# Residual matrix square roots by Newton-Schulz, then a low-mode spectral convolution

A Trainium2 kernel in Tile, and a series of changes to it. Each change is traced through the code, then its result is given.

Each image is cut into eight groups of four channels. `prep` takes group-norm statistics, `staged` scales a group, and `newton` runs five Newton-Schulz iterations as two `quartic` calls and a last step, with TensorE writing PSUM banks and ScalarE or VectorE emptying them. A round loop resumes up to `LANES` such generators in turn, and the groups of images 1 to 19 are "far": in `quartic` they transpose through VectorE and DRAM, and they also take slots from `early`, which `change` later replaces by `modes` and `inv`. `settle`, `forward` and `spectrum` store the sum in `mid` and form its 64 by 32 modes; `wide_products` or `small_products` apply the weights, and `inverse` adds the result to `mid`. Dependencies are derived from the tiles, slots are given at first write in code order per tag, and calls wrapped in `kept` are held in program order.

## The reference

~~~python
import numpy as np
import jax
import jax.numpy as jnp
def _softmax(x, axis=-1):
    return jax.nn.softmax(x, axis=axis)
def _gelu(x):
    return jax.nn.gelu(x, approximate=True)
def _silu(x):
    return jax.nn.silu(x)
def _sigmoid(x):
    return jax.nn.sigmoid(x)
def _layernorm(x, axis=-1, eps=1e-5):
    m = jnp.mean(x, axis=axis, keepdims=True)
    v = jnp.var(x, axis=axis, keepdims=True)
    return (x - m) / jnp.sqrt(v + eps)
def _scatter_add(tgt, idx, src, axis=0):
    return tgt.at[idx].add(src)
def _segment_sum(src, seg, n):
    return jax.ops.segment_sum(src, seg, n)
kernel_name = 'mk_conv_preact_d2_conv_nchw32_f4a4f8'
def setup_inputs(seed: int = 0):
    np.random.seed(seed)
    _w = jnp.asarray
    def _rec_inputs():
        import jax
        import jax.numpy as jnp
        _gk = jax.random.key(seed)
        x = 0.007807 + 0.1251 * jax.random.normal(jax.random.fold_in(_gk, 1), (32, 32, 128, 128), jnp.float32)
        return x
    x = _rec_inputs()
    def _L0_conv_setup():
        import jax, jax.numpy as jnp
        import numpy as np
        NUM_ITER = 5
        B_S, C, N_C = (32, 32, 128)
        key = jax.random.key(seed)
        X = jax.random.normal(key, (B_S, C, N_C, N_C), dtype=jnp.float32)
        A = jnp.einsum('bcij,bckj->bcik', X, X) / N_C
        A = A + 0.001 * jnp.eye(N_C, dtype=jnp.float32)
        return {'A': A}
    _L0_conv_all = _L0_conv_setup()
    _L0_conv_in = {k: v for k, v in _L0_conv_all.items() if k in ()}
    del _L0_conv_all
    def _L1_conv_setup():
        import jax, jax.numpy as jnp
        import numpy as np
        M1 = 32
        M2 = 32
        key = jax.random.key(seed)
        k1, k2, k3 = jax.random.split(key, 3)
        in_ch, out_ch = (32, 32)
        scale = 1.0 / (in_ch * out_ch)
        x = jax.random.normal(k1, (8, in_ch, 256, 256), dtype=jnp.float32)
        weights1 = scale * jax.random.uniform(k2, (in_ch, out_ch, M1, M2), dtype=jnp.float32)
        weights2 = scale * jax.random.uniform(k3, (in_ch, out_ch, M1, M2), dtype=jnp.float32)
        return {'x': x, 'weights1': weights1, 'weights2': weights2}
    _L1_conv_all = _L1_conv_setup()
    _L1_conv_in = {k: v for k, v in _L1_conv_all.items() if k in ('weights1', 'weights2', )}
    del _L1_conv_all
    return {
        "x": x,
        "L1_conv_weights1": _L1_conv_in["weights1"],
        "L1_conv_weights2": _L1_conv_in["weights2"],
    }
def reference(x, L1_conv_weights1, L1_conv_weights2):
    import jax
    import jax.numpy as jnp
    def _L0_conv_ref(A):
        import jax, jax.numpy as jnp
        import numpy as np
        NUM_ITER = 5
        B_S, C, N_C = (32, 32, 128)
        b_s, c, n_c, _ = A.shape
        A2 = A.reshape(b_s * c, n_c, n_c)
        normA = jnp.sqrt(jnp.sum(A2 * A2, axis=(1, 2)))
        Y = A2 / normA[:, None, None]
        I = jnp.eye(n_c, dtype=A.dtype)[None]
        Z = jnp.broadcast_to(I, A2.shape)
        for _ in range(NUM_ITER):
            T = 0.5 * (3.0 * I - jnp.matmul(Z, Y))
            Y = jnp.matmul(Y, T)
            Z = jnp.matmul(T, Z)
        sA = Y * jnp.sqrt(normA)[:, None, None]
        return sA.reshape(b_s, c, n_c, n_c)
    def _L1_conv_ref(x, weights1, weights2):
        import jax, jax.numpy as jnp
        import numpy as np
        M1 = 32
        M2 = 32
        B, Ci, H, W = x.shape
        Co = weights1.shape[1]
        x_dht = jnp.fft.fftn(x.astype(jnp.complex64), axes=(2, 3)).real
        top = jnp.einsum('bixy,ioxy->boxy', x_dht[:, :, :M1, :M2], weights1)
        bot = jnp.einsum('bixy,ioxy->boxy', x_dht[:, :, -M1:, :M2], weights2)
        out_dht = jnp.zeros((B, Co, H, W), dtype=x.dtype)
        out_dht = out_dht.at[:, :, :M1, :M2].set(top)
        out_dht = out_dht.at[:, :, -M1:, :M2].set(bot)
        y = jnp.fft.ifftn(out_dht.astype(jnp.complex64), axes=(2, 3)).real
        return y
    def _gn(v, G=16, eps=1e-5):
        B_, C_, H_, W_ = v.shape
        g = v.reshape(B_, G, C_ // G, H_, W_)
        m = jnp.mean(g, axis=(2, 3, 4), keepdims=True)
        s = jnp.var(g, axis=(2, 3, 4), keepdims=True)
        return ((g - m) / jnp.sqrt(s + eps)).reshape(v.shape)
    def _ln_c(v, eps=1e-6):
        m = jnp.mean(v, axis=1, keepdims=True)
        s = jnp.var(v, axis=1, keepdims=True)
        return (v - m) / jnp.sqrt(s + eps)
    def _ln_t(v, eps=1e-5):
        m = jnp.mean(v, axis=-1, keepdims=True)
        s = jnp.var(v, axis=-1, keepdims=True)
        return (v - m) / jnp.sqrt(s + eps)
    def _to_tokens(v):
        B_, C_, H_, W_ = v.shape
        return v.reshape(B_, C_, H_ * W_).transpose(0, 2, 1)
    def _from_tokens(t, like):
        B_, C_, H_, W_ = like.shape
        return t.transpose(0, 2, 1).reshape(B_, C_, H_, W_)
    x = x + _L0_conv_ref(_gn(x))
    x = x + _L1_conv_ref(_gn(x), L1_conv_weights1, L1_conv_weights2)
    return x
~~~

## The kernel

This version passes the check below.

~~~python
from contextlib import ExitStack
import concourse.bass as bass
import concourse.tile as tile
from concourse import mybir
from concourse.masks import make_identity
from concourse._compat import with_exitstack
F32 = mybir.dt.float32
AF = mybir.ActivationFunctionType
ALU = mybir.AluOpType
AX = mybir.AxisListType
PSUM = bass.MemoryType.PSUM
DRAM = bass.MemoryType.DRAM
P = 128
B = 32
C = 32
G = 16
LANES, LESS = 7, 4
FAR, NEAR = 20 / 7, 13 / 4
GROUPS = (21, 8, 3)
QA = 3 + 12 ** (1 / 3)
QR = 2 * QA - 9
QD = 39 / QA
EYE = 36 / 16
QS = EYE / QD
MS = -QA * QS
FIRST = GROUPS[0] - 1
NB = 8
EPS = 1e-5
K = 64
KK = 16
L = 32
T_FW = slice(0, 64)
T_FH = slice(64, 192)
T_IH = slice(192, 320)
T_IW = slice(320, 576)
T_COLS = 576
@with_exitstack
def conv_preact_kernel(
    ctx: ExitStack,
    tc: tile.TileContext,
    x: bass.AP,
    xt_in: bass.AP,
    wk: bass.AP,
    table: bass.AP,
    out: bass.AP,
):
    nc = tc.nc
    const = ctx.enter_context(tc.tile_pool(name="const", bufs=1))
    dram = ctx.enter_context(tc.tile_pool(name="dram", bufs=1, space=DRAM))
    tab = const.tile([P, T_COLS], F32, name="tab")
    nc.sync.dma_start(out=tab, in_=table)
    ident = const.tile([P, P], F32, name="ident")
    make_identity(nc, ident)
    eye1 = const.tile([P, 1, P], F32, name="eye")
    nc.vector.tensor_scalar_mul(eye1[:, 0, :], ident, EYE)
    eye = eye1.to_broadcast([P, 4, P])
    avg_mean = const.tile([P, P], F32, name="avg_mean")
    nc.vector.memset(avg_mean, -1.0 / 512)
    avg_v = const.tile([P, 1], F32, name="avg_v")
    nc.vector.memset(avg_v, 0.5 / (P * P))
    avg_0 = const.tile([P, 1], F32, name="avg_0")
    nc.vector.memset(avg_0, -P * P / 256)
    mid = [dram.tile([P, C, P], F32, name=f"mid{b}", tag=f"mid{b}") for b in range(B)]
    xs, od = [], []
    for i, n in enumerate(GROUPS):
        few = n <= NB
        shape = [KK // 2, P, n, 64] if few else [KK, P, B, 32]
        xs.append(dram.tile(shape, F32, name=f"xs{i}", tag=f"xs{i}"))
        shape = [KK, 4, 32, 8 * C] if few else [KK, 4, B, L * C]
        od.append(dram.tile(shape, F32, name=f"od{i}", tag=f"od{i}"))
    where = [(i, b) for i, n in enumerate(GROUPS) for b in range(n)]
    stp = ctx.enter_context(tc.tile_pool(name="stp", bufs=3))
    up = ctx.enter_context(tc.tile_pool(name="up", bufs=1))
    sp = ctx.enter_context(tc.tile_pool(name="sp", bufs=1))
    small = ctx.enter_context(tc.tile_pool(name="small", bufs=1))
    phase = ctx.enter_context(ExitStack())
    sets = phase.enter_context(tc.tile_pool(name="sets", bufs=1))
    ps8 = ctx.enter_context(tc.tile_pool(name="ps8", bufs=8, space=PSUM))
    first = ExitStack()
    early = first.enter_context(tc.tile_pool(name="early", bufs=1, side="right"))
    modes = inv = None
    diags, plain = [], []
    def change():
        nonlocal modes, inv, early
        first.close()
        early = None
        modes = ctx.enter_context(tc.tile_pool(name="modes", bufs=1, side="right"))
        inv = ctx.enter_context(tc.tile_pool(name="inv", bufs=1, side="right"))
        for i in range(2):
            diags.append(modes.tile([P, 2048], F32, name=f"diag{i}"))
            plain.append(modes.tile([P, 1024], F32, name=f"plain{i}"))
    tail = False
    def page(name):
        return modes.tile([P, 1024], F32, tag="page", name=name, bufs=3)
    def bank():
        return ps8.tile([P, 4, P], F32, tag="ps", name="ps")
    def root(v, n, tag, f=1.0):
        s0 = small.tile([P, n], F32, tag=f"{tag}_s0", name=f"{tag}_s0")
        nc.scalar.activation(s0, v, AF.Sqrt, scale=1.0 / (f * f))
        q = small.tile([P, n], F32, tag=f"{tag}_q", name=f"{tag}_q")
        nc.vector.reciprocal(q, s0)
        nc.vector.tensor_mul(q, q, v)
        nc.vector.scalar_tensor_tensor(q, q, 1.0 / (f * f), s0, ALU.mult, ALU.add)
        s = small.tile([P, n], F32, tag=f"{tag}_s", name=f"{tag}_s", bufs=2)
        nc.vector.tensor_scalar_mul(s, q, 0.5 * f)
        return s
    def moments(st, tag):
        per = st.shape[1] // G
        f = st.rearrange("p (g c) (e t) -> p g (c e) t", c=per, t=3)
        ms = small.tile([P, G], F32, tag=f"{tag}_ms", name=f"{tag}_ms")
        nc.vector.tensor_reduce(ms, f[:, :, :, 1], AX.X, ALU.add)
        yield
        pm = bank()[:, 0, 0:G]
        nc.tensor.matmul(pm, avg_mean, ms, start=True, stop=True)
        nm = small.tile([P, G], F32, tag=f"{tag}_nm", name=f"{tag}_nm", bufs=2)
        nc.vector.tensor_scalar_mul(nm, pm, 2 / per)
        d = small.tile([P, G, 2 * per], F32, tag=f"{tag}_d", name=f"{tag}_d")
        nc.vector.tensor_tensor(
            d, f[:, :, :, 1], nm[:, :, None].to_broadcast([P, G, 2 * per]), ALU.add
        )
        nc.vector.tensor_mul(d, d, d)
        nc.vector.scalar_tensor_tensor(d, d, 128.0 / per, f[:, :, :, 2], ALU.mult, ALU.add)
        return ms, nm, d
    kept = tc.keep_in_program_order
    def prep(b, made):
        st = small.tile([P, C, 6], F32, tag="a_st", name=f"a_st{b}", bufs=2)
        tiles = []
        def load(i):
            t = stp.tile([P, 4, P], F32, tag="xs", name=f"xs{b}_{i}")
            kept(nc.scalar.dma_start(out=t, in_=xt_in[b, :, 4 * i : 4 * i + 4, :]))
            tiles.append(t)
        for i in range(3):
            load(i)
        yield
        for i in range(C // 4):
            for c in range(4):
                nc.vector.bn_stats(st[:, 4 * i + c, :], tiles[i][:, c, :])
            yield
            if i + 3 < C // 4:
                load(i + 3)
        _, nm, d = yield from moments(st, "a")
        q = small.tile([P, C], F32, tag="a_qs", name=f"a_qs{b}")
        nc.vector.tensor_reduce(
            q, d.rearrange("p g (c e) -> p (g c) e", e=2), AX.X, ALU.add
        )
        yield
        pq = bank()[:, 0, 0:C]
        nc.tensor.matmul(pq, avg_mean, q, start=True, stop=True)
        v = small.tile([P, C + G], F32, tag="a_v", name=f"a_v{b}")
        nc.vector.tensor_scalar_mul(v[:, 0:C], pq, -512 / (P * P))
        yield
        vg = small.tile([P, G], F32, tag="a_vg", name=f"a_vg{b}")
        nc.vector.tensor_reduce(
            vg, v[:, 0:C].rearrange("p (g c) -> p g c", c=2), AX.X, ALU.add
        )
        nc.vector.tensor_scalar(v[:, C:], vg, 0.5, EPS, ALU.mult, ALU.add)
        s = root(v, C + G, "a_r")
        iv = small.tile([P, C + G], F32, tag="a_inv", name=f"a_inv{b}")
        nc.vector.reciprocal(iv, s)
        yield
        sc = small.tile([P, C], F32, tag="a_sc", name=f"a_sc{b}", bufs=2)
        nc.vector.tensor_scalar_mul(sc, iv[:, 0:C], MS / P)
        n = small.tile([P, G, 2], F32, tag="a_n", name=f"a_n{b}")
        nc.vector.tensor_tensor(
            n,
            s[:, 0:C].rearrange("p (g c) -> p g c", c=2),
            iv[:, C:, None].to_broadcast([P, G, 2]),
            ALU.mult,
        )
        nn = small.tile([P, C], F32, tag="a_nn", name=f"a_nn{b}")
        nc.vector.tensor_scalar_mul(
            nn, n.rearrange("p g c -> p (g c)"), P * (1.5 / EYE) ** 2
        )
        sn = root(nn, C, "a_t")
        scr = small.tile([P, C], F32, tag="a_scr", name=f"a_scr{b}", bufs=2)
        nc.vector.tensor_scalar_mul(scr, sc, QR * QS / MS)
        off = small.tile([P, G, 2], F32, tag="a_off", name=f"a_off{b}", bufs=2)
        nc.vector.tensor_tensor(
            off,
            scr.rearrange("p (g c) -> p g c", c=2),
            nm[:, :, None].to_broadcast([P, G, 2]),
            ALU.mult,
        )
        off = off.rearrange("p g c -> p (g c)")
        offm = small.tile([P, C], F32, tag="a_offm", name=f"a_offm{b}", bufs=2)
        nc.vector.tensor_scalar_mul(offm, off, MS / (QR * QS))
        made[b] = (nm, sc, offm, sn, scr, off)
        yield
    rooms = dict(b=(6, 2), xt=(10, 5), x=(4, 3), r=(4, 3), v=(3, 3), w=(3, 3), q=(3, 3), y=(4, 3))
    rooms.update(m=(3, 3), mb=(2, 1), t=(3, 2), y4=(2, 2), turn=(0, 3))
    turns = dict.fromkeys(rooms, 0)
    def four(tag, far):
        n, more = rooms[tag]
        if far:
            turns[tag] += 1
            if turns[tag] % (n + more) >= n:
                return early.tile([P, 4, P], F32, tag=tag + "_early", name=tag, bufs=more)
        return sets.tile([P, 4, P], F32, tag=tag, name=tag, bufs=n)
    def taken(ps, tag, far, f=1.0):
        t = four(tag, far)
        if f == 1.0:
            nc.scalar.copy(t, ps)
        else:
            nc.scalar.mul(t, ps, f)
        return t
    def plus(ps, f, t, tag, far):
        s = four(tag, far)
        nc.vector.scalar_tensor_tensor(s, ps, f, t, ALU.mult, ALU.add)
        return s
    def blocks(t):
        return t.rearrange("p c x -> p (c x)").rearrange("p (a c j) -> p a c j", a=4, c=4)
    def plus_eye(mb, far):
        r = four("r", far)
        if far:
            nc.gpsimd.tensor_tensor(
                blocks(r).rearrange("p a c j -> p c a j"),
                mb.rearrange("p c (a j) -> p c a j", a=4),
                eye.rearrange("p c (a j) -> p c a j", a=4),
                ALU.add,
            )
        else:
            nc.gpsimd.tensor_tensor(r, mb, eye, ALU.add)
        return r
    def products(lhsT, rhs):
        ps = bank()
        for j in range(4):
            nc.tensor.matmul(ps[:, j, :], lhsT[:, j], rhs[:, j], start=True, stop=True)
        return ps
    def transposed(t):
        ps = bank()
        for j in range(4):
            nc.tensor.transpose(ps[:, j, :], t[:, j, :], ident)
        return ps
    def is_far(b):
        return 0 < b < FIRST
    raw = {}
    def fetch(b, g):
        xt, t = four("xt", is_far(b)), four("b", is_far(b))
        kept(nc.scalar.dma_start(out=t, in_=x[b, :, 4 * g : 4 * g + 4, :]))
        kept(nc.scalar.dma_start(out=xt, in_=xt_in[b, :, 4 * g : 4 * g + 4, :]))
        raw[b, g] = xt, t
    norms = []
    def staged(b, g, nm, sc, offm, sn, scr, off):
        m = four("x", is_far(b))
        xt, mb = raw.pop((b, g))
        def on_scalar(t, x, offset, scale, c):
            c = slice(c, c + 1)
            kept(
                nc.scalar.activation(t, x, AF.Identity, bias=offset[:, c], scale=scale[:, c])
            )
        for j in range(4):
            c = 4 * g + j
            if j < 2 or not is_far(b):
                kept(
                    nc.gpsimd.tensor_scalar(
                        m[:, j, :],
                        xt[:, j, :],
                        nm[:, c // 2 : c // 2 + 1],
                        sc[:, c : c + 1],
                        ALU.add,
                        ALU.mult,
                    )
                )
            else:
                on_scalar(m[:, j, :], xt[:, j, :], offm, sc, c)
            on_scalar(mb[:, j, :], mb[:, j, :], off, scr, c)
            yield
        ready.append((xt, m, mb, plus_eye(mb, is_far(b))))
        yield
    def quartic(m, mb, r, far):
        v = plus(products(mb, m), -1 / (QA * QR * QS), m, "v", far)
        if far:
            t = four("turn", far)
            nc.vector.transpose(blocks(t), v.rearrange("p c (b i) -> p b c i", b=4))
            held = dram.tile([P, 512], F32, name="turn", tag="turn", bufs=8)
            kept(nc.sync.dma_start(out=held, in_=t.rearrange("p c x -> p (c x)")))
            yield
            w = four("w", far)
            wb = blocks(w).rearrange("p a c j -> p a (c j)")
            for b in range(4):
                rows = slice(32 * b, 32 * b + 32)
                src = held[:, P * b : P * b + P].rearrange("(a i) x -> i a x", a=4)
                kept(nc.sync.dma_start(out=wb[rows], in_=src))
            yield
            yield
            nc.gpsimd.tensor_tensor(w, w, r, ALU.add)
            w = blocks(w).rearrange("p a c j -> p c a j")
        else:
            yield
            w = plus(transposed(v), 1.0, r, "w", far)
        yield
        q = plus(products(v, w), 1 / (16 * QS * QS), eye, "q", far)
        yield
        if far:
            yield
        return q
    def newton(g, sn, xt, m, mb, r, far):
        q = yield from quartic(m, mb, r, far)
        y = taken(products(q, m), "y", far, 1 / MS)
        yield
        m = taken(products(q, y), "m", far, MS)
        yield
        mb = taken(transposed(m), "mb", far, QR * QS / MS)
        r = plus_eye(mb, far)
        yield
        q = yield from quartic(m, mb, r, far)
        pw, py = products(q, m), products(q, y)
        w, y = taken(pw, "t", far, 1 / MS), four("y4", far)
        for j in range(4):
            c = 4 * g + j
            nc.scalar.mul(y[:, j, :], py[:, j, :], sn[:, c : c + 1])
        yield
        t = plus(products(w, q), -0.5 * EYE / 1.5, eye, "t", far)
        yield
        if far:
            yield
        nc.vector.tensor_tensor(xt, products(t, y), xt, ALU.add)
        yield
    folds = {}
    settled = []
    def settle(b, g, st, xt):
        kept(nc.sync.dma_start(out=mid[b][:, 4 * g : 4 * g + 4, :], in_=xt))
        if g % 2 == 0:
            folds[b, g // 2] = sets.tile([P, 8, P], F32, tag="fold", name=f"fold{b}_{g}", bufs=3)
        f = folds[b, g // 2][:, 4 * (g % 2) : 4 * (g % 2) + 4, :]
        for half, op in enumerate((ALU.add, ALU.subtract)):
            nc.gpsimd.tensor_tensor(
                f[:, :, 64 * half : 64 * half + 64], xt[:, :, 0:64], xt[:, :, 64:128], op
            )
        for j in range(2):
            nc.vector.bn_stats(
                st[:, 2 * g + j, :], xt[:, 2 * j : 2 * j + 2, :].rearrange("p c h -> p (c h)")
            )
        settled.append((b, g))
        yield
    def forward(b, q, u):
        fs = [folds.pop((b, 2 * q + i)) for i in range(2)]
        ps = bank()
        out = ps.rearrange("p j x -> p (j x)").rearrange("p (c h) -> p c h", h=64)
        cos, sin = (slice(T_FW.start + 32 * i, T_FW.start + 32 * i + 32) for i in range(2))
        for i in (1, 0):
            rows = slice(64 * i + 32, 64 * i + 64)
            kept(
                nc.tensor.matmul(
                    out[rows, :, 1:64], tab[:, sin], fs[i][:, :, 65:128], start=True, stop=True
                )
            )
            rows = slice(64 * i, 64 * i + 32)
            kept(
                nc.tensor.matmul(out[rows], tab[:, cos], fs[i][:, :, 0:64], start=True, stop=True)
            )
        for i in (1, 0):
            rows = slice(64 * i + 32, 64 * i + 64)
            kept(
                nc.tensor.matmul(
                    out[rows, :, 0], tab[:, cos], fs[i][:, :, 64], start=True, stop=True
                )
            )
        sw = sp.tile([P, 4, P], F32, tag="sp", name="sw", bufs=2)
        nc.scalar.copy(sw, ps)
        yield
        ps = transposed(sw)
        for i in range(2):
            c = 8 * q + 4 * i
            nc.scalar.copy(
                u[:, :, :, c : c + 4].rearrange("h s l c -> h (s l) c"),
                ps[:, :, 64 * i : 64 * i + 64].rearrange("h c m -> h m c"),
            )
        yield
    def spectrum(b, u, st):
        uv = u.rearrange("h s (t e l) c -> h s e t (l c)", e=2, l=4)
        ps = [bank() for _ in range(2)]
        for s in range(2):
            for i in range(2):
                for e in range(2):
                    rows = slice(64 * i, 64 * i + 64)
                    nc.tensor.matmul(
                        ps[i][64 * e : 64 * e + 64, 0:2, :],
                        tab[rows, T_FH.start + s * K : T_FH.start + (s + 1) * K],
                        uv[rows, s, e],
                        start=(s == 0),
                        stop=(s == 1),
                    )
        z = sp.tile([P, 4, P], F32, tag="sp", name="z", bufs=2)
        for i in range(2):
            nc.scalar.copy(
                z.rearrange("p t (l i c) -> p (t l) i c", i=2, c=G)[:, :, i, :],
                ps[i].rearrange("p a x -> p (a x)")[:, 0:256].rearrange("p (m c) -> p m c", c=G),
            )
        yield
        ms, _, d = yield from moments(st, "b")
        yield
        q = small.tile([P, G], F32, tag="b_qs", name=f"b_qs{b}")
        nc.vector.tensor_reduce(q, d, AX.X, ALU.add)
        qr = small.tile([P, 8, G], F32, tag="b_qr", name=f"b_qr{b}")
        nc.vector.tensor_copy(qr, q[:, None, :].to_broadcast([P, 8, G]))
        mr = small.tile([P, 2, G], F32, tag="b_mr", name=f"b_mr{b}")
        nc.vector.tensor_copy(mr, ms[:, None, :].to_broadcast([P, 2, G]))
        yield
        pv = bank()[:, 0, :]
        nc.tensor.matmul(
            pv[:, 0:1], qr.rearrange("p l g -> p (l g)"), avg_v, start=True, stop=True
        )
        nc.tensor.matmul(
            pv[0:C, 1:2], mr.rearrange("p c g -> p (c g)"), avg_0, start=True, stop=True
        )
        v = small.tile([P, 2], F32, tag="b_v", name=f"b_v{b}")
        nc.vector.tensor_scalar(v[:, 0:1], pv[:, 0:1], 1.0, EPS, ALU.mult, ALU.add)
        nc.vector.tensor_copy(v[0:C, 1:2], pv[0:C, 1:2])
        yield
        s = root(v[:, 0:1], 1, "b_r", 256.0)
        r = small.tile([P, 1], F32, tag="b_inv", name=f"b_inv{b}")
        nc.vector.reciprocal(r, s)
        yield
        ps = transposed(z)
        spec = sp.tile([P, 4, P], F32, tag="sp", name=f"spec{b}", bufs=2)
        spec = spec.rearrange("p a x -> p (a x)").rearrange("p (k q t) -> p k q t", q=4, t=8)
        nc.scalar.activation(
            spec.rearrange("p k q t -> p t (k q)"),
            ps.rearrange("p t (e k) -> p (t e) k", e=2),
            AF.Identity,
            scale=r,
        )
        nc.vector.scalar_tensor_tensor(
            spec[0:C, 0, 0, 0:1], v[0:C, 1:2], r[0:C], spec[0:C, 0, 0, 0:1], ALU.mult, ALU.add
        )
        yield
        i, j = where[b]
        kept(
            nc.sync.dma_start(
                out=xs[i][:, :, j, :].rearrange("k p m -> p k m"),
                in_=spec.rearrange("p (k e) q t -> p k (e q t)", e=KK // xs[i].shape[0]),
            )
        )
        yield
    def wide_products(i):
        n = GROUPS[i]
        wts = [t.rearrange("p (l q t o) -> p l q t o", l=4, q=4, t=4) for t in diags]
        xks = [t.rearrange("p (b m) -> p b m", b=B) for t in plain]
        def load(step):
            kk, h = divmod(step, 2)
            for l4 in range(4):
                rows = slice(32 * l4, 32 * l4 + 32)
                kept(nc.sync.dma_start(out=wts[h][rows, l4], in_=wk[kk, rows, h]))
            if not h:
                kept(nc.sync.dma_start(out=xks[kk % 2][:, 0:n, :], in_=xs[i][kk, :, 0:n, :]))
        def store(kk, om):
            kept(
                nc.sync.dma_start(
                    out=od[i][kk].rearrange("q b x -> (q b) x"),
                    in_=om,
                )
            )
        for t in diags + plain:
            nc.gpsimd.memset(t, 0.0)
        load(0)
        load(1)
        done = None
        for step in range(2 * KK):
            yield
            kk, h = divmod(step, 2)
            wt, xk = wts[h], xks[kk % 2]
            if not h:
                om = page(f"om{i}_{kk}")
            pm = bank()
            for t in range(4):
                for q in range(4):
                    nc.tensor.matmul(
                        pm[32 * q : 32 * q + 32, t, :],
                        xk[:, :, 8 * q + 4 * h + t],
                        wt[:, :, q, t, :],
                        start=True,
                        stop=True,
                    )
            nc.scalar.copy(
                om.rearrange("p (o l) -> p o l", l=L)[:, :, 16 * h : 16 * h + 16],
                pm.rearrange("p t (l o) -> p o (t l)", l=4),
            )
            if done and not h:
                store(*done)
            if h:
                done = kk, om
            if step + 2 < 2 * KK:
                load(step + 2)
        store(*done)
        yield
    def small_products(i):
        n = GROUPS[i]
        parts = [slice(32 * q, 32 * q + 4 * n) for q in range(4)] if n < NB else [slice(0, P)]
        size = 4 * n * 64
        xks = [
            t[:, size * j : size * j + size].rearrange("p (b m) -> p b m", m=64)
            for t in diags
            for j in range(2048 // size)
        ]
        wts = [t.rearrange("p (e q t o) -> p e q t o", e=2, q=4, t=4) for t in plain] + late_wts
        def load_weights(kk):
            if kk < 2 or not late:
                kept(nc.sync.dma_start(out=wts[kk % len(wts)], in_=wk[kk]))
        def load_spectra(k2):
            for l4 in range(4):
                rows = slice(32 * l4, 32 * l4 + 32)
                kept(
                    nc.sync.dma_start(
                        out=xks[k2 % len(xks)][rows, n * l4 : n * l4 + n, :],
                        in_=xs[i][k2, rows, 0:n, :],
                    )
                )
        def store(k2, om):
            for rows in parts:
                kept(
                    nc.sync.dma_start(
                        out=od[i][2 * k2 : 2 * k2 + 2].rearrange("e q b x -> (q b) e x")[rows],
                        in_=om.rearrange("p (e x) -> p e x", e=2)[rows],
                    )
                )
        for t in diags:
            nc.gpsimd.memset(t, 0.0)
        for kk in range(2):
            load_weights(kk)
        for k2 in range(len(xks)):
            load_spectra(k2)
        done = None
        for kk in range(KK):
            yield
            k2, e = divmod(kk, 2)
            wt, xk = wts[kk % len(wts)], xks[k2 % len(xks)]
            if not e:
                pm = bank()
            for t in range(8):
                for q in range(4):
                    nc.tensor.matmul(
                        pm[32 * q : 32 * q + 4 * n, 2 * e + t // 4, 32 * (t % 4) : 32 * (t % 4) + 32],
                        xk[:, :, 32 * e + 8 * q + t],
                        wt[:, t // 4, q, t % 4, :],
                        start=True,
                        stop=True,
                    )
            if kk + len(wts) < KK:
                load_weights(kk + len(wts))
            if done and not e:
                store(*done)
            if e:
                om = page(f"om{i}_{k2}")[:, 0:512]
                for j, rows in enumerate(parts):
                    copy = nc.vector.tensor_copy if j % 2 else nc.scalar.copy
                    copy(om[rows], pm.rearrange("p a x -> p (a x)")[rows])
                done = k2, om
                if k2 + len(xks) < KK // 2:
                    load_spectra(k2 + len(xks))
        store(*done)
        yield
    obs = {}
    yts = {}
    def load_products(b):
        if b < B and b not in obs:
            g, n = where[b]
            few = GROUPS[g] <= NB
            ob = page(f"or{b}") if few else inv.tile([P, 1024], F32, tag="ob", name=f"ob{b}", bufs=2)
            if few:
                src, dst = od[g][:, :, n : 4 * GROUPS[g] : GROUPS[g], :].rearrange("k q l x -> (k q) l x"), "p (l x) -> p l x"
            else:
                src, dst = od[g][:, :, n, :].rearrange("k q x -> (k q) x"), "p (l x) -> p (l x)"
            for e in range(2):
                kept(nc.sync.dma_start(out=ob[64 * e : 64 * e + 64].rearrange(dst, l=4), in_=src))
            obs[b] = ob
    def load_input(b, e):
        if b >= B or (b, e) in yts:
            return
        yts[b, e] = []
        for i in range(2):
            o = 16 * e + 8 * i
            turn = len(yts) + i
            if late and turn % 2:
                y = late[0].tile([P, 8, P], F32, tag="yt_late", name=f"yt{b}_{o}", bufs=8)
            else:
                y = inv.tile([P, 8, P], F32, tag="yt", name=f"yt{b}_{o}", bufs=6)
            kept(nc.sync.dma_start(out=y, in_=mid[b][:, o : o + 8, :]))
            yts[b, e].append(y)
    stores = []
    def store():
        while stores:
            b, o, y = stores.pop(0)
            kept((nc.scalar if tail else nc.sync).dma_start(out=out[b, :, o : o + 8, :], in_=y))
    sums = []
    def unfold():
        while sums:
            b, o, y, d = sums.pop(0)
            engine = nc.vector if tail and o % 16 else nc.gpsimd
            for half, op in enumerate((ALU.subtract, ALU.add)):
                yh = y[:, :, 64 * half : 64 * half + 64]
                engine.tensor_tensor(yh, yh, d, op)
            stores.append((b, o, y))
    def inverse(b):
        more = where[b][1] < GROUPS[where[b][0]] - 1
        load_products(b)
        load_input(b, 0)
        yield
        ob = obs[b]
        if GROUPS[where[b][0]] <= NB:
            ob = inv.tile([P, 1024], F32, tag="ob", name=f"ob{b}", bufs=2)
            nc.scalar.copy(
                ob.rearrange("p (o t l) -> p o t l", t=8, l=4),
                obs[b].rearrange("p (l t o) -> p o t l", l=4, t=8),
            )
        ob = ob.rearrange("p (e j m) -> p e j m", e=2, j=4)
        if more:
            load_products(b + 1)
        pg = [bank() for _ in range(2)]
        for j in range(4):
            for e in range(2):
                rows = slice(64 * e, 64 * e + 64)
                nc.tensor.matmul(
                    pg[e][:, j, :], ob[rows, e, j, :], tab[rows, T_IH], start=True, stop=True
                )
        gts = []
        for e in range(2):
            gts.append(inv.tile([P, 4, P], F32, tag="gt", name=f"gt{b}_{e}", bufs=3))
            nc.scalar.copy(gts[e], pg[e])
        unfold()
        yield
        for e in range(2):
            store()
            py = [bank().rearrange("p j x -> p (j x)") for _ in range(4)]
            py = [p.rearrange("p (s c h) -> p s c h", s=2, h=64) for p in py]
            cos, sin = (slice(T_IW.start + P * i, T_IW.start + P * i + P) for i in range(2))
            for s, table, h, g in (
                (0, cos, slice(0, 64), slice(0, 64)),
                (1, sin, slice(1, 64), slice(65, 128)),
                (1, cos, slice(0, 1), slice(64, 65)),
            ):
                for i in range(4):
                    rows = slice(32 * i, 32 * i + 32)
                    nc.tensor.matmul(
                        py[i][:, s, :, h],
                        tab[rows, table],
                        gts[e][rows, :, g],
                        start=True,
                        stop=True,
                    )
            d = page(f"d{b}_{e}").rearrange("p (c h) -> p c h", h=64)
            for i in range(2):
                for j in range(2):
                    n = 2 * (1 - i) + j
                    nc.scalar.copy(d[:, 4 * n : 4 * n + 4, :], py[n][:, 1])
                for j in range(2):
                    y = yts[b, e][i][:, 4 * j : 4 * j + 4, :]
                    y = y.rearrange("p c (s h) -> p c s h", s=2)
                    half = py[2 * i + j][:, 0, :, None, :].to_broadcast([P, 4, 2, 64])
                    nc.vector.tensor_tensor(y, half, y, ALU.add)
                unfold()
                sums.append((b, 16 * e + 8 * i, yts[b, e][i], d[:, 8 * i : 8 * i + 8, :]))
                if not i:
                    yield
            if not e:
                load_input(b, 1)
            elif more:
                load_input(b + 1, 0)
            yield
        if not more:
            unfold()
            yield
            store()
    made = {}
    preps = []
    posts = []
    specs = []
    prods = []
    backs = []
    def step(queue):
        if queue and next(queue[0], queue) is queue:
            queue.pop(0)
    late = []
    late_wts = []
    lanes = [None] * LANES
    due = 0
    todo = [(b, g) for b in range(B) for g in range(C // 4)]
    fetches = list(todo)
    stages = list(todo)
    ready = []
    ended = {}
    def stage():
        b, g = stages.pop(0)
        if g == 0:
            while b not in made:
                step(preps)
            if b + 1 < B:
                preps.append(prep(b + 1, made))
        norms.append(staged(b, g, *made[b]))
        if fetches:
            fetch(*fetches.pop(0))
    def end(b, g, xt):
        if g == 0:
            u = up.tile([P, 2, L, G], F32, tag="u", name=f"u{b}")
            st = small.tile([P, G, 6], F32, tag="b_st", name=f"b_st{b}", bufs=2)
            ended[b] = (u, st)
        u, st = ended[b]
        posts.append(settle(b, g, st, xt))
        if g % 4 == 3:
            posts.append(forward(b, g // 4, u))
        if g == C // 4 - 1:
            posts.append(last(b, u, st))
    def last(b, u, st):
        specs.append(spectrum(b, u, st))
        i, n = where[b]
        if n == GROUPS[i] - 1:
            specs.append(follow(i))
        return
        yield
    def follow(i):
        prods.append((small_products if GROUPS[i] <= NB else wide_products)(i))
        backs.append(finish(prods))
        for b in range(B):
            if where[b][0] == i:
                backs.append(inverse(b))
        yield
    def finish(queue):
        while queue:
            yield
    preps.append(prep(0, made))
    fetch(*fetches.pop(0))
    stage()
    fetch(*fetches.pop(0))
    rounds = 0
    while todo or any(lanes) or posts or specs or prods or backs:
        tail = not todo and not any(lanes)
        if early and len(settled) >= FIRST * (C // 4):
            change()
        if tail and not posts and not late:
            phase.close()
            late.append(ctx.enter_context(tc.tile_pool(name="late", bufs=1)))
            for kk in range(2, KK):
                late_wts.append(late[0].tile([P, 2, 4, 4, C], F32, name=f"wt{kk}_late"))
                nc.gpsimd.dma_start(out=late_wts[-1], in_=wk[kk])
        for i in range(LANES):
            step(norms)
            far = todo and is_far(todo[0][0])
            room = lanes[i] is None and (far or LANES - lanes.count(None) < LESS)
            if todo and room and rounds >= due:
                due = max(due, rounds - 1) + (FAR if far else NEAR)
                while norms:
                    step(norms)
                b, g = todo.pop(0)
                xt = ready[0][0]
                lanes[i] = (b, g, xt, newton(g, made[b][3], *ready.pop(0), far))
                if stages:
                    stage()
            if lanes[i] is not None:
                b, g, xt, steps = lanes[i]
                if next(steps, lanes) is lanes:
                    lanes[i] = None
                    end(b, g, xt)
            if i == 1:
                step(preps)
            if i == 2 or tail:
                step(specs)
            if i == 3 or tail:
                step(posts)
            if i == 0 or tail:
                step(prods)
            if i == 0 and (rounds % 5 or len(ended) > B - 6) or tail and not (posts or specs):
                step(backs)
        rounds += 1
def _order():
    import numpy as np
    return np.concatenate([np.arange(65), np.arange(127, 64, -1)])
def _table():
    import numpy as np
    k = np.concatenate([np.arange(32), np.arange(96, 128)]).reshape(4, KK).T.reshape(K)
    n = _order()
    row = 2 * np.pi * (np.outer(n, k) % P) / P
    col = 2 * np.pi * (np.outer(n, np.arange(L)) % P) / P
    t = np.zeros((P, T_COLS))
    t[:, T_FW] = np.concatenate([np.cos(col), np.sin(col)], 1)
    half = np.concatenate([np.cos(row), -np.sin(row)], 1)[0:64]
    half[0] = np.concatenate([k % 2 == 0, k % 2 == 1])
    t[:, T_FH] = np.tile(half, (2, 1))
    half = np.concatenate([np.cos(row)[0:64], np.sin(row)[0:64]])
    half[0], half[64] = k % 2 == 0, -(k % 2)
    t[:, T_IH] = np.tile(half.T, (2, 1))
    t[:, T_IW] = np.tile(np.concatenate([np.cos(col).T, np.sin(col).T], 1) / (P * P), (4, 1))
    return t.astype(np.float32)
_OUT = (B, P, C, P)
def kernel(**inputs):
    import numpy as np
    import concourse.bacc as bacc
    from concourse.bass_utils import run_bass_kernel_spmd
    nc = bacc.Bacc("TRN2", target_bir_lowering=False, num_devices=1)
    order = _order()
    x = np.asarray(inputs["x"])[:, :, order][..., order]
    w = np.stack([np.asarray(inputs[f"L1_conv_weights{i}"]) for i in (1, 2)])
    w = w.reshape(2, G, 2, 2, 4, 4, 2, KK, 2, 4, 4).transpose(7, 10, 2, 1, 8, 0, 6, 9, 3, 5, 4)
    arrays = {
        "in_x": np.ascontiguousarray(x.transpose(0, 2, 1, 3)),
        "in_xt": np.ascontiguousarray(x.transpose(0, 3, 1, 2)),
        "in_wk": np.ascontiguousarray(w).reshape(KK, P, 2, 4, 4, C),
        "in_table": _table(),
    }
    aps = {
        n: nc.dram_tensor(n, a.shape, mybir.dt.from_np(a.dtype), kind="ExternalInput").ap()
        for n, a in arrays.items()
    }
    args = [aps[f"in_{n}"] for n in ("x", "xt", "wk", "table")]
    args.append(nc.dram_tensor("out", _OUT, F32, kind="ExternalOutput").ap())
    with tile.TileContext(nc) as tc:
        conv_preact_kernel(tc, *args)
    r = run_bass_kernel_spmd(nc, [arrays], core_ids=[0])
    out = np.empty((B, C, P, P), np.float32)
    out[:, :, order[:, None], order[None, :]] = r.results[0]["out"].transpose(0, 2, 3, 1)
    return out
~~~

## The check

Each version is built for the chip and then run in the instruction-level simulator with its race detector on. The run must end, and the outputs must be finite and agree with the reference within bounds. A version can fail by a data race (a PSUM bank conflict among them), a semaphore race, a deadlock, NaN or inf, wrong values, a read of memory that it has not written, or a refusal by the build. The simulator fills memory that was never written with NaN and refuses most reads of bytes that still belong to an earlier tile. Tile gives a tile its slot at its first write; tiles of one tag take their slots in the order in which the code first writes them, while other ready work may be reordered; a deadlock over slots is found when the kernel is built.

## Change 1, to the kernel above

~~~diff
--- before.py
+++ after.py
@@ -14,8 +14,8 @@
 B = 32
 C = 32
 G = 16
-LANES, LESS = 7, 4
-FAR, NEAR = 20 / 7, 13 / 4
+LANES, LESS = 9, 5
+FAR, NEAR = 27 / 9, 25 / 5
 GROUPS = (21, 8, 3)
 QA = 3 + 12 ** (1 / 3)
 QR = 2 * QA - 9
@@ -101,7 +101,7 @@
         nc.vector.reciprocal(q, s0)
         nc.vector.tensor_mul(q, q, v)
         nc.vector.scalar_tensor_tensor(q, q, 1.0 / (f * f), s0, ALU.mult, ALU.add)
-        s = small.tile([P, n], F32, tag=f"{tag}_s", name=f"{tag}_s", bufs=2)
+        s = small.tile([P, n], F32, tag=f"{tag}_s", name=f"{tag}_s", bufs=3)
         nc.vector.tensor_scalar_mul(s, q, 0.5 * f)
         return s
     def moments(st, tag):
@@ -186,8 +186,8 @@
         nc.vector.tensor_scalar_mul(offm, off, MS / (QR * QS))
         made[b] = (nm, sc, offm, sn, scr, off)
         yield
-    rooms = dict(b=(6, 2), xt=(10, 5), x=(4, 3), r=(4, 3), v=(3, 3), w=(3, 3), q=(3, 3), y=(4, 3))
-    rooms.update(m=(3, 3), mb=(2, 1), t=(3, 2), y4=(2, 2), turn=(0, 3))
+    rooms = dict(b=(5, 2), xt=(10, 5), x=(4, 3), r=(5, 2), v=(3, 3), w=(3, 2), q=(3, 2), y=(4, 3))
+    rooms.update(m=(4, 2), mb=(2, 2), t=(3, 2), y4=(2, 2), turn=(0, 4))
     turns = dict.fromkeys(rooms, 0)
     def four(tag, far):
         n, more = rooms[tag]
@@ -267,7 +267,7 @@
             yield
         ready.append((xt, m, mb, plus_eye(mb, is_far(b))))
         yield
-    def quartic(m, mb, r, far):
+    def quartic(m, mb, r, far, wide):
         v = plus(products(mb, m), -1 / (QA * QR * QS), m, "v", far)
         if far:
             t = four("turn", far)
@@ -286,34 +286,31 @@
             nc.gpsimd.tensor_tensor(w, w, r, ALU.add)
             w = blocks(w).rearrange("p a c j -> p c a j")
         else:
-            yield
+            yield from rest
             w = plus(transposed(v), 1.0, r, "w", far)
-        yield
+        yield from rest
         q = plus(products(v, w), 1 / (16 * QS * QS), eye, "q", far)
-        yield
-        if far:
-            yield
+        yield from rest
         return q
+    rest = (None, None)
     def newton(g, sn, xt, m, mb, r, far):
-        q = yield from quartic(m, mb, r, far)
+        q = yield from quartic(m, mb, r, far, False)
         y = taken(products(q, m), "y", far, 1 / MS)
-        yield
+        yield from rest
         m = taken(products(q, y), "m", far, MS)
-        yield
+        yield from rest
         mb = taken(transposed(m), "mb", far, QR * QS / MS)
         r = plus_eye(mb, far)
-        yield
-        q = yield from quartic(m, mb, r, far)
+        yield from rest
+        q = yield from quartic(m, mb, r, far, True)
         pw, py = products(q, m), products(q, y)
         w, y = taken(pw, "t", far, 1 / MS), four("y4", far)
         for j in range(4):
             c = 4 * g + j
             nc.scalar.mul(y[:, j, :], py[:, j, :], sn[:, c : c + 1])
-        yield
+        yield from rest
         t = plus(products(w, q), -0.5 * EYE / 1.5, eye, "t", far)
-        yield
-        if far:
-            yield
+        yield from rest
         nc.vector.tensor_tensor(xt, products(t, y), xt, ALU.add)
         yield
     folds = {}
@@ -668,7 +665,7 @@
     prods = []
     backs = []
     def step(queue):
-        if queue and next(queue[0], queue) is queue:
+        while queue and next(queue[0], queue) is queue:
             queue.pop(0)
     late = []
     late_wts = []
@@ -735,8 +732,9 @@
         for i in range(LANES):
             step(norms)
             far = todo and is_far(todo[0][0])
-            room = lanes[i] is None and (far or LANES - lanes.count(None) < LESS)
-            if todo and room and rounds >= due:
+            under_way = [is_far(lane[0]) for lane in lanes if lane]
+            room = far or under_way.count(False) + 0.6 * under_way.count(True) < LESS
+            if lanes[i] is None and todo and room and rounds >= due:
                 due = max(due, rounds - 1) + (FAR if far else NEAR)
                 while norms:
                     step(norms)
@@ -756,9 +754,9 @@
                 step(specs)
             if i == 3 or tail:
                 step(posts)
-            if i == 0 or tail:
+            if i == 0 and rounds % 3 or tail:
                 step(prods)
-            if i == 0 and (rounds % 5 or len(ended) > B - 6) or tail and not (posts or specs):
+            if i == 0 and rounds % 2 or tail and not (posts or specs):
                 step(backs)
         rounds += 1
 def _order():
~~~

The change raises the lanes to nine with new start spacings, re-sizes `rooms`, spaces most `newton` and `quartic` stages by two rounds through `rest`, lets `step` run on past finished generators, and alters the start rule and the pace of `prods` and `backs`. Two things are to be checked: whether every `four` tile and PSUM bank gets a slot without a circular wait, and whether the larger pools fit in SBUF.

A far lane starts every 27 / 9 = 3 rounds, a near lane every 25 / 5 = 5. A far `m` is written 9 rounds after its lane's start and last read by `products(q, m)` at 20; a near one lives from 8 to 18. Let the last far lane, turn 152, start in round R. Turns 150 to 152 are 0, 1, 2 modulo 6, so their `m` sit in `sets` until R + 14, R + 17 and R + 20. Eight far lanes count 4.8, so near lanes start at R + 3 and R + 8 and write `m` at R + 11 and R + 16. Each time four are live, and `m=(4, 2)` gives four. At the same crossing `v`, `w` and `q` peak at three live tiles in their three slots of `sets`, and `r` needs no more than its five. `xt` peaks at three far and seven near tiles in ten slots. `inverse` keeps four banks over a yield, `small_products` one, any other step at most two: seven of eight.

`sets` is 48 tiles of 2 KiB plus 12 KiB of folds, 108 KiB. The five small pools take 25.1, `modes` 36, `inv` 38. The sum, 207.1, is under the 208 KiB usable by the Trainium skill's "SBUF — State Buffer".

Verdict: it passes the check.

Result: the version passed the check.

## Change 2, to the kernel above

~~~diff
--- before.py
+++ after.py
@@ -24,6 +24,7 @@
 QS = EYE / QD
 MS = -QA * QS
 FIRST = GROUPS[0] - 1
+MORE = FIRST * 8 + 6
 NB = 8
 EPS = 1e-5
 K = 64
@@ -69,7 +70,7 @@
         shape = [KK, 4, 32, 8 * C] if few else [KK, 4, B, L * C]
         od.append(dram.tile(shape, F32, name=f"od{i}", tag=f"od{i}"))
     where = [(i, b) for i, n in enumerate(GROUPS) for b in range(n)]
-    stp = ctx.enter_context(tc.tile_pool(name="stp", bufs=3))
+    stp = ctx.enter_context(tc.tile_pool(name="stp", bufs=4))
     up = ctx.enter_context(tc.tile_pool(name="up", bufs=1))
     sp = ctx.enter_context(tc.tile_pool(name="sp", bufs=1))
     small = ctx.enter_context(tc.tile_pool(name="small", bufs=1))
~~~

The change adds a constant `MORE` and gives the pool `stp`, which holds the `xs` tiles that `prep` loads, four buffers instead of three. Two things are to be checked: whether `stp` still fits in SBUF beside `sets`, `modes` and `inv` once `change` has run, and whether the loads in `prep` still hand each `bn_stats` the tile of its own four channels.

`stp` has the one tag `xs`, a [P, 4, P] float32 tile of 2 KiB per partition, so four buffers take 8 KiB. `const`, `up`, `sp` and `small` take 18.75. `sets` has 47 tiles of 2 KiB and three folds of 4 KiB, 106 in all. That makes 132.75 KiB. Before `change`, `early` adds 36 tiles, 72 KiB. After it, `modes` adds 16 + 8 + 12 = 36 and `inv` 8 + 24 + 6 = 38. The larger sum is 206.75 KiB, within the 208 KiB that a partition has for tiles. `MORE` is a Python integer and takes no buffer.

In `prep`, `load(i)` fetches channels 4i to 4i + 3 and `tiles.append(t)` puts the tile at index i, whichever slot it received. The four `bn_stats` read `tiles[i][:, c, :]` and write `st[:, 4 * i + c, :]`. `load(i + 3)` follows them in the code. A slot is reused only after the four reads of its old tile, and these reads wait for no later load, so eight loads pass through four slots in order.

Verdict: it passes the check.

Result: the version passed the check.

## Change 3, on top of change 1

~~~diff
--- before.py
+++ after.py
@@ -186,8 +186,8 @@
         nc.vector.tensor_scalar_mul(offm, off, MS / (QR * QS))
         made[b] = (nm, sc, offm, sn, scr, off)
         yield
-    rooms = dict(b=(5, 2), xt=(10, 5), x=(4, 3), r=(5, 2), v=(3, 3), w=(3, 2), q=(3, 2), y=(4, 3))
-    rooms.update(m=(4, 2), mb=(2, 2), t=(3, 2), y4=(2, 2), turn=(0, 4))
+    rooms = dict(b=(6, 2), xt=(10, 5), x=(4, 3), r=(4, 3), v=(3, 3), w=(3, 3), q=(3, 3), y=(4, 3))
+    rooms.update(m=(3, 3), mb=(2, 1), t=(3, 2), y4=(2, 2), turn=(0, 3))
     turns = dict.fromkeys(rooms, 0)
     def four(tag, far):
         n, more = rooms[tag]
@@ -271,18 +271,22 @@
         v = plus(products(mb, m), -1 / (QA * QR * QS), m, "v", far)
         if far:
             t = four("turn", far)
-            nc.vector.transpose(blocks(t), v.rearrange("p c (b i) -> p b c i", b=4))
+            form = "p c (b i) -> p b c i" if wide else "p c (i b) -> p b c i"
+            nc.vector.transpose(blocks(t), v.rearrange(form, b=4))
             held = dram.tile([P, 512], F32, name="turn", tag="turn", bufs=8)
             kept(nc.sync.dma_start(out=held, in_=t.rearrange("p c x -> p (c x)")))
-            yield
+            yield from rest
             w = four("w", far)
             wb = blocks(w).rearrange("p a c j -> p a (c j)")
-            for b in range(4):
-                rows = slice(32 * b, 32 * b + 32)
-                src = held[:, P * b : P * b + P].rearrange("(a i) x -> i a x", a=4)
-                kept(nc.sync.dma_start(out=wb[rows], in_=src))
-            yield
-            yield
+            if wide:
+                for b in range(4):
+                    rows = slice(32 * b, 32 * b + 32)
+                    src = held[:, P * b : P * b + P].rearrange("(a i) x -> i a x", a=4)
+                    kept(nc.sync.dma_start(out=wb[rows], in_=src))
+            else:
+                src = held.rearrange("(a i) (b x) -> (i b) a x", a=4, b=4)
+                kept(nc.sync.dma_start(out=wb, in_=src))
+            yield from rest
             nc.gpsimd.tensor_tensor(w, w, r, ALU.add)
             w = blocks(w).rearrange("p a c j -> p c a j")
         else:
~~~

The change returns `rooms` to its earlier slot counts under nine lanes, and in the first `quartic` of a far lane transposes strided columns so that one DMA replaces four. Two things are to be checked: whether the single DMA leaves the transpose of `v` in `w`, and whether the slots for `m`, `r`, `w` and `turn` come free in code order without a circular wait.

With `p c (i b) -> p b c i`, the 32 by 32 block transposes leave v[32a + j, c, 4i + b] in row 32a + i, column 128b + 32c + j of `held`. `(a i) (b x) -> (i b) a x` brings it to partition 4i + b, so `w` receives the transpose.

A far lane now writes `m` 10 rounds after its start and last reads it by `products(q, m)` into `pw` at 22. Turns 150 to 152 are 0, 1, 2 modulo 6, so with `m=(3, 3)` the last three far `m` tiles fill all three slots of `sets`. If the last lane starts in round R, the others started at R - 6 and R - 3, and the first slot is freed in R + 16. Eight far lanes count 4.8, below `LESS`, so a near lane starts at R + 3 and needs a fourth `m` in R + 11.

Its `transposed(m)` takes a `ps` bank in R + 13. Banks are first written in code order, so the `pw` of R + 16 waits for that bank, the bank for the near `m`, the near `m` for a slot, and the slot for `pw`.

Verdict: it deadlocks.

Result: the version deadlocked.

~~~text
DeadlockException: Deadlock detected!
Tile m_22717 (needed by I-22718, InstActivation from kernel.py::204) is waiting for a slot of tag 'm' (without tag= or offset=, a tile's tag is its name) of pool 'sets' (bufs=3); all of that tag's slots are held by m_22350, m_22526, m_22637.
If the tiles on a line above must be live at the same time, raise bufs= for their tag or give some of them another tag.
  line 807, in kernel: with tile.TileContext(nc) as tc:
~~~

## Change 4, to the kernel above

~~~diff
--- before.py
+++ after.py
@@ -735,8 +735,9 @@
         for i in range(LANES):
             step(norms)
             far = todo and is_far(todo[0][0])
-            room = lanes[i] is None and (far or LANES - lanes.count(None) < LESS)
-            if todo and room and rounds >= due:
+            under_way = [is_far(lane[0]) for lane in lanes if lane]
+            room = far or under_way.count(False) + 0.6 * under_way.count(True) < LESS
+            if lanes[i] is None and todo and room and rounds >= due:
                 due = max(due, rounds - 1) + (FAR if far else NEAR)
                 while norms:
                     step(norms)
@@ -756,9 +757,9 @@
                 step(specs)
             if i == 3 or tail:
                 step(posts)
-            if i == 0 or tail:
+            if i == 0 and rounds % 3 or tail:
                 step(prods)
-            if i == 0 and (rounds % 5 or len(ended) > B - 6) or tail and not (posts or specs):
+            if i == 0 and rounds % 2 or tail and not (posts or specs):
                 step(backs)
         rounds += 1
 def _order():
~~~

The change counts a far lane as 0.6 when it decides whether a near lane may start, and steps `prods` in two rounds of three and `backs` in every second round before the tail. Two things are to be checked: whether the near and far tiles that now overlap get slots without a circular wait, and whether no `small_products` run that began before `late` was filled still needs weights that `load_weights` then skips.

`m` is written by `taken(products(q, y), "m", far, MS)`, 7 rounds after a far start and 4 after a near one. A far `m` is last read by `products(q, m)` into `pw` at 15. Turns 150 to 152 are 0, 1, 2 modulo 6, so the last three far `m` tiles go to the three slots of `sets`. If the last far lane starts in round R, the others started at R - 6 and R - 3, and the first slot is freed by the `pw` of R + 9.

Six far lanes now count 3.6, below `LESS`, so the first near lane starts at R + 3. In R + 7 the last far lane and then the near lane write an `m`: the fourth for three slots. The near `transposed(m)` takes a `ps` bank in R + 8. Banks are first written in code order, so the `pw` of R + 9 waits for that bank, the bank for the near `m`, the near `m` for a slot, and the slot for `pw`.

`small_products(1)` needs 18 resumptions, 27 rounds, and the 24 groups of images 29 to 31 span about 78. Its weights are all loaded before `late` is filled.

Verdict: it deadlocks.

Result: the version deadlocked.

~~~text
DeadlockException: Deadlock detected!
Tile m_23169 (needed by I-23170, InstActivation from kernel.py::204) is waiting for a slot of tag 'm' (without tag= or offset=, a tile's tag is its name) of pool 'sets' (bufs=3); all of that tag's slots are held by m_22812, m_22983, m_23150.
If the tiles on a line above must be live at the same time, raise bufs= for their tag or give some of them another tag.
  line 806, in kernel: with tile.TileContext(nc) as tc:
~~~

## Change 5, on top of change 1

~~~diff
--- before.py
+++ after.py
@@ -69,7 +69,7 @@
         shape = [KK, 4, 32, 8 * C] if few else [KK, 4, B, L * C]
         od.append(dram.tile(shape, F32, name=f"od{i}", tag=f"od{i}"))
     where = [(i, b) for i, n in enumerate(GROUPS) for b in range(n)]
-    stp = ctx.enter_context(tc.tile_pool(name="stp", bufs=3))
+    stp = ctx.enter_context(tc.tile_pool(name="stp", bufs=5))
     up = ctx.enter_context(tc.tile_pool(name="up", bufs=1))
     sp = ctx.enter_context(tc.tile_pool(name="sp", bufs=1))
     small = ctx.enter_context(tc.tile_pool(name="small", bufs=1))
@@ -186,25 +186,25 @@
         nc.vector.tensor_scalar_mul(offm, off, MS / (QR * QS))
         made[b] = (nm, sc, offm, sn, scr, off)
         yield
-    rooms = dict(b=(5, 2), xt=(10, 5), x=(4, 3), r=(5, 2), v=(3, 3), w=(3, 2), q=(3, 2), y=(4, 3))
-    rooms.update(m=(4, 2), mb=(2, 2), t=(3, 2), y4=(2, 2), turn=(0, 4))
+    rooms = dict(b=(4, 2), xt=(10, 4), x=(3, 2), r=(5, 2), v=(3, 3), w=(3, 2), q=(4, 2), y=(4, 2))
+    rooms.update(m=(4, 2), mb=(2, 1), t=(3, 2), y4=(2, 2), turn=(0, 4))
     turns = dict.fromkeys(rooms, 0)
-    def four(tag, far):
-        n, more = rooms[tag]
-        if far:
+    def four(tag, more):
+        n, m = rooms[tag]
+        if more:
             turns[tag] += 1
-            if turns[tag] % (n + more) >= n:
-                return early.tile([P, 4, P], F32, tag=tag + "_early", name=tag, bufs=more)
+            if turns[tag] % (n + m) >= n:
+                return early.tile([P, 4, P], F32, tag=tag + "_early", name=tag, bufs=m)
         return sets.tile([P, 4, P], F32, tag=tag, name=tag, bufs=n)
-    def taken(ps, tag, far, f=1.0):
-        t = four(tag, far)
+    def taken(ps, tag, more, f=1.0):
+        t = four(tag, more)
         if f == 1.0:
             nc.scalar.copy(t, ps)
         else:
             nc.scalar.mul(t, ps, f)
         return t
-    def plus(ps, f, t, tag, far):
-        s = four(tag, far)
+    def plus(ps, f, t, tag, more):
+        s = four(tag, more)
         nc.vector.scalar_tensor_tensor(s, ps, f, t, ALU.mult, ALU.add)
         return s
     def blocks(t):
@@ -271,18 +271,22 @@
         v = plus(products(mb, m), -1 / (QA * QR * QS), m, "v", far)
         if far:
             t = four("turn", far)
-            nc.vector.transpose(blocks(t), v.rearrange("p c (b i) -> p b c i", b=4))
+            form = "p c (b i) -> p b c i" if wide else "p c (i b) -> p b c i"
+            nc.vector.transpose(blocks(t), v.rearrange(form, b=4))
             held = dram.tile([P, 512], F32, name="turn", tag="turn", bufs=8)
             kept(nc.sync.dma_start(out=held, in_=t.rearrange("p c x -> p (c x)")))
-            yield
+            yield from rest
             w = four("w", far)
             wb = blocks(w).rearrange("p a c j -> p a (c j)")
-            for b in range(4):
-                rows = slice(32 * b, 32 * b + 32)
-                src = held[:, P * b : P * b + P].rearrange("(a i) x -> i a x", a=4)
-                kept(nc.sync.dma_start(out=wb[rows], in_=src))
-            yield
-            yield
+            if wide:
+                for b in range(4):
+                    rows = slice(32 * b, 32 * b + 32)
+                    src = held[:, P * b : P * b + P].rearrange("(a i) x -> i a x", a=4)
+                    kept(nc.sync.dma_start(out=wb[rows], in_=src))
+            else:
+                src = held.rearrange("(a i) (b x) -> (i b) a x", a=4, b=4)
+                kept(nc.sync.dma_start(out=wb, in_=src))
+            yield from rest
             nc.gpsimd.tensor_tensor(w, w, r, ALU.add)
             w = blocks(w).rearrange("p a c j -> p c a j")
         else:
~~~

The change gives `stp` five buffers, re-sizes `rooms`, renames the flag of `four`, `taken` and `plus`, and fetches the first far transpose with one DMA. Two things are to be checked: whether `stp`, `sets`, `modes`, `inv` and the other pools together stay within the SBUF of a partition, and whether that DMA puts the transpose of `v` into `w` row by row.

`stp` is now five tiles of 2 KiB, 10 KiB per partition. The first numbers in `rooms` sum to 47, so `sets` takes 94 KiB plus three folds of 4 KiB, 106. `const` takes 3.8, `up` 4, `sp` 4 and `small` 7.3. `change` closes `early` and opens `modes`, with 16 for `diag`, 8 for `plain` and 12 for `page`, 36 KiB. That makes 171.1. `inv` asks for 8 for `ob`, 24 for `yt` and 6 for `gt`, 38 KiB. The Trainium skill's "SBUF — State Buffer" leaves about 208 KiB usable, so about 36.9 remain, less than the 38 that `inv` asks for.

The single DMA is right: `held` row 32a + i, column 128b + 32c + j holds v[32a + j, c, 4i + b], and `(i b) a x` reads it into partition 4i + b.

Verdict: the build refuses it.

Result: the version was refused by the build.

~~~text
ValueError: Not enough space for pool "inv" with 38 kb per partition, max_allocated=0 in MemoryType.SB. There was 36.75 kb per partition left
  Pool allocated at kernel.py:88
  line 808, in kernel: conv_preact_kernel(tc, *args)
~~~
